# A change to a kernel

A Trainium2 kernel in raw Bass. Each change is traced through the code before it is run; then its result is given, and at the end why.

## The inputs

The reference program's inputs, by name, type and shape:

~~~text
r_dense_t: float32 [512, 256]
ids: int32 [512, 26]
tbl_0: float32 [1000, 64]
tbl_1: float32 [12500, 64]
tbl_2: float32 [1250, 64]
tbl_3: float32 [12500, 64]
tbl_4: float32 [12500, 64]
tbl_5: float32 [125000, 64]
tbl_6: float32 [1000, 64]
tbl_7: float32 [12500, 64]
tbl_8: float32 [1000, 64]
tbl_9: float32 [12500, 64]
tbl_10: float32 [125000, 64]
tbl_11: float32 [1250, 64]
tbl_12: float32 [1250, 64]
tbl_13: float32 [1250, 64]
tbl_14: float32 [1250, 64]
tbl_15: float32 [1000, 64]
tbl_16: float32 [1250, 64]
tbl_17: float32 [12500, 64]
tbl_18: float32 [1000, 64]
tbl_19: float32 [12500, 64]
tbl_20: float32 [12500, 64]
tbl_21: float32 [1000, 64]
tbl_22: float32 [1000, 64]
tbl_23: float32 [125000, 64]
tbl_24: float32 [1000, 64]
tbl_25: float32 [1250, 64]
W_top1: float32 [768, 512]
b_top1: float32 [512]
W_top2: float32 [512, 256]
b_top2: float32 [256]
W_top3: float32 [256, 1]
L0_rec_Wd: float32 [128, 256]
L0_rec_gd: float32 [128]
L0_rec_bd: float32 [128]
L0_rec_Ws: float32 [128, 64]
L0_rec_gs: float32 [128]
L0_rec_bs: float32 [128]
L0_rec_Wsi: float32 [32, 26]
L0_rec_gsi: float32 [32]
L0_rec_bsi: float32 [32]
L0_rec_Wl: float32 [512, 528]
L0_rec_gl: float32 [512]
L0_rec_bl: float32 [512]
~~~

## The kernel

This version passes the check below. Parts that the changes do not touch are left out, as marked.

~~~python
from contextlib import ExitStack
import numpy as np
import concourse.bass as bass
from concourse import mybir
ALU = mybir.AluOpType
ACT = mybir.ActivationFunctionType
AX = mybir.AxisListType
F32 = mybir.dt.float32
I32 = mybir.dt.int32
P = 128
BATCH = 512
TILES = BATCH // P
NT = 26
D = 64
E = 128
PROJ = 32
HALVES = 2
HALF = P // HALVES
GATHERS = HALF * NT // P
BLOCKS = 4
BS = HALF // BLOCKS
MB = HALVES * BS
COLS = BS * PROJ
SLOTS = PROJ + 2
ZC = PROJ + 1
DENSE = 256
DK = DENSE // P
MAXD = 512
DIMS = 384
ZK = DIMS // P
H1 = 512
H2 = 256
EPS = 1e-5
PAIR_CHUNKS = 5
FEATS = PAIR_CHUNKS + 1
AUX = P - PROJ
SX, ONE = AUX - 2, AUX - 1
def new_gathers(j):
    first = -(-j * BS * NT // P)
    return range(first, -(-(j + 1) * BS * NT // P))
def block_gathers(j):
    out = []
    for i in range(GATHERS):
        lo = max(i * P // NT, j * BS)
        hi = min(((i + 1) * P - 1) // NT, (j + 1) * BS - 1)
        if lo <= hi:
            out.append((i, lo - j * BS, hi - lo + 1))
    return out
SPREADS = [(j, i, lo, n) for j in range(BLOCKS) for i, lo, n in block_gathers(j)]
SPREAD_AT = np.concatenate([[0], np.cumsum([n for _, _, _, n in SPREADS])]).astype(int)
def pair_chunks():
    def rect(js, lo):
        return [(j, i) for j in js for i in range(lo[0], lo[1])]
    return [rect(range(0, 4), (0, 32)), rect(range(4, 8), (0, 32)), rect(range(8, 16), (8, 24)),
            rect(range(16, 24), (16, 32)), rect(list(range(8, 16)) + list(range(24, 32)), (24, 32))]
def columns(widths):
    at, out = 0, {}
    for name, w in widths:
        out[name] = (at, at + w)
        at += w
    return out, at
VEC, VECS = columns([("gs", 1), ("gd", 1), ("bd", 1), ("gl", ZK), ("bl", ZK), ("b1", H1 // P), ("b2", H2 // P),
                     ("w3", H2 // P), ("gi", 5), ("bi", 5), ("gj", 5), ("bj", 5)])
CON, CONS = columns([("ident", P), ("centre", P), ("pick_i", 5 * PROJ), ("pick_j", 5 * PROJ), ("is_x", 5),
                     ("not_x", 5), ("spread", int(SPREAD_AT[-1]))])
def build(nc, table, ids, offsets, dense, consts, vecs, bs_row, wd_t, ws2, wsi_rep, wl_t, w1_t, w2_t, out):
    with ExitStack() as ctx:
        def sb(name, shape, dt=F32):
            return ctx.enter_context(nc.sbuf_tensor(name, shape, dt))
        def sem(name):
            return ctx.enter_context(nc.semaphore(name))
        banks = [ctx.enter_context(nc.psum_tensor(f"bank{i}", [P, 512], F32)) for i in range(8)]
        turn_ps, gram_ps, spread_ps, wide_ps, pair_ps = banks[0:3] + banks[6:8]
# ... lines 74 to 95 left out
        w2 = sb("w2", [P, H1 // P, H2])
# ... lines 97 to 121 left out
        sq = sb("sq", [E, MB, PROJ])
        var_p = sb("var_p", [E, MB])
# ... lines 124 to 128 left out
        packed = sb("packed", [P, 3, P])
        feats_t = sb("feats_t", [P, FEATS, P])
        z_stats = sb("z_stats", [P, 6])
        z_mv = sb("z_mv", [P, 2])
        z_std_sb = sb("z_std_sb", [P, 1])
        z_rstd = sb("z_rstd", [P, 1])
        z_n = sb("z_n", [P, DIMS])
        z_t = sb("z_t", [P, ZK, P])
        h1_dense = sb("h1_dense", [P, H1 // P, BATCH])
        h1_sum = sb("h1_sum", [P, H1 // P, P])
        h1_t = sb("h1_t", [P, H1 // P, P])
        h2_t = sb("h2_t", [P, H2 // P, P])
        y_row = sb("y_row", [1, BATCH])
        s_ids, s_con, s_vec, s_ws, s_wsi, s_bs, s_dense, s_wd, s_wl, s_w12, s_out = map(sem, (
            "s_ids", "s_con", "s_vec", "s_ws", "s_wsi", "s_bs", "s_dense", "s_wd", "s_wl", "s_w12", "s_out"))
        s_rows = [sem(f"s_rows{g}") for g in range(TILES * BLOCKS)]
        s_ids_sum, s_ids_t, s_idx = map(sem, ("s_ids_sum", "s_ids_t", "s_idx"))
        s_zeroed_w, s_w1d, s_hd_ps, s_hd, s_h1_sum = map(sem, ("s_zeroed_w", "s_w1d", "s_hd_ps", "s_hd", "s_h1_sum"))
        s_zeroed, s_ws_ps, s_ws_c, s_gram_ps, s_gram = map(sem, ("s_zeroed", "s_ws_ps", "s_ws_c", "s_gram_ps", "s_gram"))
        s_ws_cg, s_proj_ps, s_proj_w = map(sem, ("s_ws_cg", "s_proj_ps", "s_proj_w"))
        s_wsi_mean, s_wsi_m, s_wsi_c, s_spread, s_shift_ps, s_shift = map(sem, (
            "s_wsi_mean", "s_wsi_m", "s_wsi_c", "s_spread", "s_shift_ps", "s_shift"))
        s_pair_v, s_aux_ij, s_aux_w, s_wl_aux_ps, s_wl_aux, s_wl_g = map(sem, (
            "s_pair_v", "s_aux_ij", "s_aux_w", "s_wl_aux_ps", "s_wl_aux", "s_wl_g"))
        s_dt_ps, s_dt, s_x_ps, s_x_stats, s_x_mv, s_x_std, s_x_rstd, s_x_n, s_xt_ps, s_xt, s_xs_ps, s_xs = map(sem, (
            "s_dt_ps", "s_dt", "s_x_ps", "s_x_stats", "s_x_mv", "s_x_std", "s_x_rstd", "s_x_n", "s_xt_ps", "s_xt",
            "s_xs_ps", "s_xs"))
        s_turn, s_emb_t, s_gram_rows, s_prod, s_var_e, s_var_c, s_std_e, s_rstd_e, s_emb_n = map(sem, (
            "s_turn", "s_emb_t", "s_gram_rows", "s_prod", "s_var_e", "s_var_c", "s_std_e", "s_rstd_e", "s_emb_n"))
        s_spread_ps, s_spr, s_proj, s_sq, s_var_p, s_std_p, s_rstd_p, s_terms, s_pair_ps, s_pairs = map(sem, (
            "s_spread_ps", "s_spr", "s_proj", "s_sq", "s_var_p", "s_std_p", "s_rstd_p", "s_terms",
            "s_pair_ps", "s_pairs"))
        s_packed = sem("s_packed")
        s_feats, s_ft_ps, s_ft, s_wide, s_z_stats, s_z_mv, s_z_std, s_z_rstd, s_z_n, s_zt_ps, s_zt = map(sem, (
            "s_feats", "s_ft_ps", "s_ft", "s_wide", "s_z_stats", "s_z_mv", "s_z_std", "s_z_rstd", "s_z_n", "s_zt_ps",
            "s_zt"))
        s_h1_ps, s_h1, s_h2_ps, s_h2, s_y_ps, s_y = map(sem, ("s_h1_ps", "s_h1", "s_h2_ps", "s_h2", "s_y_ps", "s_y"))
        def c(name):
            a, b = CON[name]
            return con[:, a:b]
        def v(name, k=0):
            a = VEC[name][0] + k
            return vec[:, a:a + 1]
        ident = c("ident")
        BLOCKS_ALL = TILES * BLOCKS
        FINISH = BLOCKS - 1 + 4
        LAST = BLOCKS * (TILES - 1) + FINISH + 3
        block = ctx.enter_context(nc.Block())
        @block.sync
        def _(sp):
            sp.dma_start(ids_raw[:], ids).then_inc(s_ids, 16)
            sp.dma_start(ids_off[:], offsets).then_inc(s_ids, 16)
            sp.dma_start(con[:], consts).then_inc(s_con, 16)
            sp.dma_start(ws_sb[:], ws2).then_inc(s_ws, 16)
            sp.dma_start(wsi_raw[:], wsi_rep.rearrange("i p c -> p i c")).then_inc(s_wsi, 16)
            sp.dma_start(vec[:], vecs).then_inc(s_vec, 16)
            sp.dma_start(dense_sb[:], dense.rearrange("t p c -> p t c")).then_inc(s_dense, 16)
            sp.dma_start(wd[:], wd_t.rearrange("(k p) e -> p k e", p=P)).then_inc(s_wd, 16)
            sp.dma_start(w1[:, ZK:ZK + DK, :], w1_t[DIMS:, :].rearrange("(k p) o -> p k o", p=P)).then_inc(s_w1d, 16)
            sp.wait_ge(s_zeroed_w, 4)
            sp.dma_start(proj_w[D:D + 1, 0, :], bs_row).then_inc(s_bs, 16)
            sp.dma_start(proj_w[0:1, 1, :], bs_row).then_inc(s_bs, 16)
            sp.dma_start(wl[:, 0:PAIR_CHUNKS, :], wl_t.rearrange("(k p) o -> p k o", p=P)).then_inc(s_wl, 16)
            sp.dma_start(w1[:, 0:ZK, :], w1_t[0:DIMS, :].rearrange("(k p) o -> p k o", p=P)).then_inc(s_w12, 16)
            sp.dma_start(w2[:], w2_t.rearrange("(k p) o -> p k o", p=P)).then_inc(s_w12, 16)
            sp.wait_ge(s_y, TILES)
            sp.dma_start(out, y_row[:]).then_inc(s_out, 16)
            sp.wait_ge(s_out, 16)
        @block.gpsimd
        def _(pool):
            pool.memset(ones[:], 1.0).then_inc(s_zeroed, 1)
            pool.memset(eps[:], EPS).then_inc(s_zeroed, 1)
            pool.memset(terms[:, :, :, 0:1], 1.0).then_inc(s_zeroed, 1)
            pool.memset(feats[:, 0:SX], 0.0).then_inc(s_zeroed, 1)
            pool.memset(feats[:, ONE:ONE + 1], 1.0).then_inc(s_zeroed, 1)
            pool.memset(aux_w[:], 0.0).then_inc(s_zeroed, 1)
            pool.wait_ge(s_idx, 1)
            for t in range(TILES):
                for j in range(BLOCKS):
                    for i in new_gathers(j):
                        for h in range(HALVES):
                            at = (t * HALVES + h) * GATHERS + i
                            pool.indirect_dma_start(
                                emb[:, t, i, h * D:(h + 1) * D], None, table,
                                bass.IndirectOffsetOnAxis(ap=idx[:, at:at + 1], axis=0),
                            ).then_inc(s_rows[t * BLOCKS + j], 16)
        @block.tensor
        def _(pe):
            pe.wait_ge(s_con, 16)
            pe.wait_ge(s_ids_sum, 1)
            n = TILES * HALVES * GATHERS
            pe.transpose(turn_ps[:, 0:n], ids_sum[:], ident[0:n, 0:n]).then_inc(s_ids_t, 1)
            pe.wait_ge(s_ws, 16)
            pe.matmul(gram_ps[:, 0:P], c("centre"), ws_sb[:], start=True, stop=True).then_inc(s_ws_ps, 1)
            pe.wait_ge(s_ws_c, 1)
            pe.matmul(spread_ps[:, 0:P], ws_c[:], ws_c[:], start=True, stop=True).then_inc(s_gram_ps, 1)
            pe.wait_ge(s_ws_cg, 1)
            pe.transpose(proj_ps[0][:, 0:P], ws_cg[:], ident).then_inc(s_proj_ps, 1)
# ... lines 227 to 246 left out
            def dense_layer1(m):
                pe.wait_ge(s_w1d, 16)
                if m >= 2:
                    pe.wait_ge(s_hd, m - 1)
                for k in range(DK):
                    last = pe.matmul(proj_ps[1 + m % 2][:], w1[:, ZK + k, m * P:(m + 1) * P], dense_t[:, :, k, :],
                                     start=(k == 0), stop=(k == DK - 1))
                last.then_inc(s_hd_ps, 1)
            dense_layer1(0)
            dense_layer1(1)
            for t in range(TILES):
                pe.wait_ge(s_x_n, t + 1)
                last = pe.transpose(wide_ps[:, t * P:(t + 1) * P], x_n[:, t, :], ident)
            last.then_inc(s_xt_ps, 1)
            def sum_x():
                pe.wait_ge(s_xt, 1)
                pe.wait_ge(s_shift, 1)
                for t in range(TILES):
                    last = pe.matmul(pair_ps[:, t:t + 1], x_t[:, t, :], ones[:, 0:1], start=True, stop=True)
                last.then_inc(s_xs_ps, 1)
            def aux_weights():
                pe.wait_ge(s_wl, 16)
                pe.wait_ge(s_aux_w, 3)
                for k in range(PAIR_CHUNKS):
                    last = pe.matmul(wide_ps[:], aux_w[:, k, :], wl[:, k, :], start=(k == 0),
                                     stop=(k == PAIR_CHUNKS - 1))
                last.then_inc(s_wl_aux_ps, 1)
            def turn_free(g):
                pe.wait_ge(s_emb_t, g)
                t, j = divmod(g - 2 - FINISH, BLOCKS)
                if t >= 0 and j == 0:
                    pe.wait_ge(s_ft, 2 * (t + 1))
                if t >= 0 and j == 2:
                    pe.wait_ge(s_zt, t + 1)
                if t >= 0 and j == 3:
                    pe.wait_ge(s_y, t + 1)
            def turn(g):
                t, j = divmod(g, BLOCKS)
                pe.wait_ge(s_rows[g], 16 * HALVES * len(new_gathers(j)))
                if g == 0:
                    pe.wait_ge(s_idx, 1)
                if g:
                    turn_free(g)
                for n, i in enumerate(new_gathers(j)):
                    last = pe.transpose(turn_ps[:, n * P:(n + 1) * P], emb[:, t, i, :], ident)
                last.then_inc(s_turn, 1)
            def gram_rows(g):
                pe.wait_ge(s_emb_t, g + 1)
                if g == 0:
                    pe.wait_ge(s_gram, 2)
                if g:
                    pe.wait_ge(s_prod, g)
                for n, _ in enumerate(new_gathers(g % BLOCKS)):
                    last = pe.matmul(gram_ps[:, n * P:(n + 1) * P], emb_t[:, g % 2, n * P:(n + 1) * P], gram[:],
                                     start=True, stop=True)
                last.then_inc(s_gram_rows, 1)
            def spread_rows(g):
                t, j = divmod(g, BLOCKS)
                pe.wait_ge(s_emb_n, g + 1)
                if g == 0:
                    pe.wait_ge(s_spread, len(SPREADS))
                if g:
                    pe.wait_ge(s_spr, HALVES * g)
                mine = [k for k, s in enumerate(SPREADS) if s[0] == j]
                for k in mine:
                    _, i, lo, n = SPREADS[k]
                    last = pe.matmul(spread_ps[:, lo * PROJ:(lo + n) * PROJ], emb_n[:, t % 2, i, :],
                                     spread[:, SPREAD_AT[k]:SPREAD_AT[k + 1], :], start=(k == mine[0]),
                                     stop=(k == mine[-1]), skip_group_check=True)
                last.then_inc(s_spread_ps, 1)
            def project(g):
                if g == 0:
                    pe.wait_ge(s_hd, H1 // P)
                    pe.wait_ge(s_bs, 32)
                    pe.wait_ge(s_shift, 2 * HALVES)
                    pe.wait_ge(s_x_n, TILES)
                for h in range(HALVES):
                    n = HALVES * g + h
                    pe.wait_ge(s_spr, n + 1)
                    if n >= 3:
                        pe.wait_ge(s_terms, n - 2)
                    pe.matmul(proj_ps[n % 3][:], proj_w[:, h, :], spr[:, g % 2, h, :], start=True, stop=True)\
                      .then_inc(s_proj, 1)
            def pair(g):
                pe.wait_ge(s_terms, HALVES * (g + 1))
                if g == 0:
                    pe.wait_ge(s_xs, 1)
                if g:
                    pe.wait_ge(s_pairs, g)
                for m in range(MB):
                    q, b = divmod(m, MB // 4)
                    last = pe.matmul(pair_ps[PROJ * q:PROJ * (q + 1), b * ZC:(b + 1) * ZC],
                                     terms[:, g % 2, m, 2:SLOTS], terms[:, g % 2, m, 0:ZC], start=True, stop=True,
                                     tile_position=(0, PROJ * q))
                last.then_inc(s_pair_ps, 1)
            def turn_feats(t, part):
                pe.wait_ge(s_feats, t + 1)
                if part == 0:
                    pe.wait_ge(s_emb_t, min(4 * t + FINISH + 2, BLOCKS_ALL))
                if part:
                    pe.wait_ge(s_ft, 2 * t + 1)
                if part == 0:
                    pe.wait_ge(s_packed, t + 1)
                parts = [feats[:, P:2 * P], feats[:, 2 * P:3 * P], packed[:, 0, :], packed[:, 1, :], packed[:, 2, :],
                         feats[:, 0:P]]
                for n, k in enumerate((range(0, 4), range(4, FEATS))[part]):
                    last = pe.transpose(turn_ps[:, n * P:(n + 1) * P], parts[k], ident)
                last.then_inc(s_ft_ps, 1)
            def wide(t):
                pe.wait_ge(s_ft, 2 * (t + 1))
                if t == 0:
                    pe.wait_ge(s_wl_g, PAIR_CHUNKS)
                    pe.wait_ge(s_wl_aux, 1)
                if t:
                    pe.wait_ge(s_h1_sum, t)
                for k in range(FEATS):
                    last = pe.matmul(wide_ps[:], feats_t[:, k, :], wl[:, k, :], start=(k == 0), stop=(k == FEATS - 1))
                last.then_inc(s_wide, 1)
            def turn_z(t):
                pe.wait_ge(s_z_n, t + 1)
                pe.wait_ge(s_emb_t, min(4 * t + FINISH + 4, BLOCKS_ALL))
                pe.wait_ge(s_ft, 2 * (t + 1))
                for k in range(ZK):
                    last = pe.transpose(turn_ps[:, k * P:(k + 1) * P], z_n[:, k * P:(k + 1) * P], ident)
                last.then_inc(s_zt_ps, 1)
            def layer1(t):
                pe.wait_ge(s_zt, t + 1)
                if t == 0:
                    pe.wait_ge(s_w12, 32)
                for m in range(H1 // P):
                    for k in range(ZK):
                        last = pe.matmul(wide_ps[:, m * P:(m + 1) * P], w1[:, k, m * P:(m + 1) * P], z_t[:, k, :],
                                         start=(k == 0), stop=(k == ZK - 1))
                last.then_inc(s_h1_ps, 1)
            def layer2(t):
                pe.wait_ge(s_h1, t + 1)
                pe.wait_ge(s_emb_t, min(4 * t + FINISH + 5, BLOCKS_ALL))
                pe.wait_ge(s_zt, t + 1)
                for m in range(H2 // P):
                    for k in range(H1 // P):
                        last = pe.matmul(turn_ps[:, m * P:(m + 1) * P], w2[:, k, m * P:(m + 1) * P], h1_t[:, k, :],
                                         start=(k == 0), stop=(k == H1 // P - 1))
                last.then_inc(s_h2_ps, 1)
            def layer3(t):
                pe.wait_ge(s_h2, t + 1)
                for k in range(H2 // P):
                    last = pe.matmul(turn_ps[0:1, 2 * P:3 * P], v("w3", k), h2_t[:, k, :],
                                     start=(k == 0), stop=(k == H2 // P - 1))
                last.then_inc(s_y_ps, 1)
            turn(0)
            dense_layer1(2)
            sum_x()
            dense_layer1(3)
            for s in range(LAST + 1):
                t, j = divmod(s - FINISH, BLOCKS)
                if s < BLOCKS_ALL:
                    gram_rows(s)
                if s + 1 < BLOCKS_ALL:
                    turn(s + 1)
                if 0 <= s - 1 < BLOCKS_ALL:
                    spread_rows(s - 1)
                if t >= 0 and j == 2:
                    turn_z(t)
                if t >= 0 and j == 3:
                    layer2(t)
                if 0 <= s - 2 < BLOCKS_ALL:
                    project(s - 2)
                if s == 3:
                    aux_weights()
                if t >= 0 and j == 0:
                    turn_feats(t, 0)
                if t >= 0 and j == 1:
                    wide(t)
                if t >= 0 and j == 2:
                    layer1(t)
                if t >= 0 and j == 3:
                    layer3(t)
                if 0 <= s - 3 < BLOCKS_ALL:
                    pair(s - 3)
                if t >= 0 and j == 0:
                    turn_feats(t, 1)
        @block.scalar
        def _(act):
            act.wait_ge(s_ws_ps, 1)
            act.copy(ws_c[:], gram_ps[:, 0:P]).then_inc(s_ws_c, 1)
            act.wait_ge(s_gram_ps, 1)
            act.wait_ge(s_zeroed_w, 4)
            for h in range(HALVES):
                a = slice(h * D, (h + 1) * D)
# ... lines 436 to 451 left out
            act.wait_ge(s_x_mv, TILES)
            act.activation(x_std[:], x_mv[:, :, 1], ACT.Sqrt, bias=eps[:]).then_inc(s_x_std, 1)
            def copy_dense_layer1(m):
                act.wait_ge(s_hd_ps, m + 1)
                act.activation(h1_dense[:, m, :], proj_ps[1 + m % 2][:], ACT.Identity, bias=v("b1", m)).then_inc(s_hd, 1)
            copy_dense_layer1(0)
            copy_dense_layer1(1)
            act.wait_ge(s_xt_ps, 1)
            act.activation(x_t[:], wide_ps[:].rearrange("e (t b) -> e t b", b=P), ACT.Identity, bias=v("bd"),
                           scale=v("gd")).then_inc(s_xt, 1)
            def copy_sums():
                act.wait_ge(s_xs_ps, 1)
                act.copy(x_sum[:], pair_ps[:, 0:TILES]).then_inc(s_xs, 1)
            def copy_aux():
                act.wait_ge(s_wl_aux_ps, 1)
                act.copy(wl[:, PAIR_CHUNKS, :], wide_ps[:]).then_inc(s_wl_aux, 1)
            def copy_turned(g):
                act.wait_ge(s_turn, g + 1)
                if g >= 2:
                    act.wait_ge(s_gram_rows, g - 1)
                n = len(new_gathers(g % BLOCKS)) * P
                act.copy(emb_t[:, g % 2, 0:n], turn_ps[:, 0:n]).then_inc(s_emb_t, 1)
            def copy_spread(g):
                act.wait_ge(s_spread_ps, g + 1)
                if g >= 2:
                    act.wait_ge(s_proj, HALVES * (g - 1))
                for h in range(HALVES):
                    a = slice(h * D, (h + 1) * D)
                    act.copy(spr[a, g % 2, h, :], spread_ps[a, :]).then_inc(s_spr, 1)
            def row_std(g):
                act.wait_ge(s_var_c, g + 1)
                if g:
                    act.wait_ge(s_rstd_e, g)
                n = HALVES * len(new_gathers(g % BLOCKS))
                act.activation(std_e[:, 0:n], var_c[:, 0:n], ACT.Sqrt, bias=eps[:]).then_inc(s_std_e, 1)
            def proj_std(g):
                act.wait_ge(s_var_p, g + 1)
                if g:
                    act.wait_ge(s_rstd_p, g)
                act.activation(std_p[:], var_p[:], ACT.Sqrt, bias=eps[:], scale=1.0 / PROJ).then_inc(s_std_p, 1)
            def z_std(t):
                act.wait_ge(s_z_mv, t + 1)
                act.activation(z_std_sb[:], z_mv[:, 1:2], ACT.Sqrt, bias=eps[:]).then_inc(s_z_std, 1)
            def squares(g):
                if g:
                    act.wait_ge(s_var_p, g)
                for h in range(HALVES):
                    n = HALVES * g + h
                    act.wait_ge(s_proj, n + 1)
                    act.activation(sq[:, h * BS:(h + 1) * BS, :],
                                   proj_ps[n % 3][:].rearrange("e (b p) -> e b p", p=PROJ), ACT.Square)\
                       .then_inc(s_sq, 1)
            def copy_pairs(g):
                t, j = divmod(g, BLOCKS)
                act.wait_ge(s_pair_ps, g + 1)
                if j == 0 and t:
                    act.wait_ge(s_feats, t)
                n = MB // 4
                act.copy(pairs[:, :, j * n:(j + 1) * n].rearrange("p j b -> p b j"),
                         pair_ps[:, 0:n * ZC].rearrange("p (b j) -> p b j", j=ZC)).then_inc(s_pairs, 1)
            def pack_pairs(t):
                act.wait_ge(s_feats, t + 1)
                if t:
                    act.wait_ge(s_ft_ps, 2 * t)
                grid = feats[:, P:AUX + ZC * PROJ].rearrange("b (j i) -> b j i", i=PROJ)
                act.copy(packed[:, 0, :].rearrange("b (j i) -> b j i", i=16), grid[:, 8:16, 8:24])
                act.copy(packed[:, 1, :].rearrange("b (j i) -> b j i", i=16), grid[:, 16:24, 16:32])
                act.copy(packed[:, 2, :].rearrange("b (a j i) -> b a j i", a=2, i=8),
                         grid[:, 8:, 24:32].rearrange("b (a j) i -> b a j i", j=8)[:, 0::2]).then_inc(s_packed, 1)
            def copy_feats(t, part):
                act.wait_ge(s_ft_ps, 2 * t + part + 1)
                if part == 0 and t:
                    act.wait_ge(s_wide, t)
                a, b = ((0, 4), (4, FEATS))[part]
                act.copy(feats_t[:, a:b, :], turn_ps[:, 0:(b - a) * P].rearrange("p (k b) -> p k b", b=P))\
                   .then_inc(s_ft, 1)
            def scale_z(t):
                act.wait_ge(s_zt_ps, t + 1)
                if t:
                    act.wait_ge(s_h1_ps, t)
                for k in range(ZK):
                    last = act.activation(z_t[:, k, :], turn_ps[:, k * P:(k + 1) * P], ACT.Identity,
                                          bias=v("bl", k), scale=v("gl", k))
                last.then_inc(s_zt, 1)
            def relu1(t):
                act.wait_ge(s_h1_sum, t + 1)
                if t:
                    act.wait_ge(s_h2_ps, t)
                act.activation(h1_t[:], h1_sum[:], ACT.Relu).then_inc(s_h1, 1)
            def relu2(t):
                act.wait_ge(s_h2_ps, t + 1)
                if t:
                    act.wait_ge(s_y_ps, t)
                for m in range(H2 // P):
                    last = act.activation(h2_t[:, m, :], turn_ps[:, m * P:(m + 1) * P], ACT.Relu, bias=v("b2", m))
                last.then_inc(s_h2, 1)
            def copy_y(t):
                act.wait_ge(s_y_ps, t + 1)
                src = turn_ps[0:1, 2 * P:3 * P].rearrange("o (h q j b) -> o h j q b", h=2, q=2, j=BLOCKS)
                dst = y_row[0:1, t * P:(t + 1) * P].rearrange("o (h j q b) -> o h j q b", h=2, q=2, j=BLOCKS)
                for h in range(2):
                    last = act.copy(dst[:, h], src[:, h])
                last.then_inc(s_y, 1)
            copy_turned(0)
            copy_dense_layer1(2)
            copy_sums()
            copy_dense_layer1(3)
            for s in range(LAST + 1):
                t, j = divmod(s - FINISH, BLOCKS)
                if t >= 0 and j == 0:
                    pack_pairs(t)
                if s + 1 < BLOCKS_ALL:
                    copy_turned(s + 1)
                if 0 <= s - 1 < BLOCKS_ALL:
                    copy_spread(s - 1)
                if t >= 0 and j == 2:
                    scale_z(t)
                if t >= 0 and j == 3:
                    relu2(t)
                if s < BLOCKS_ALL:
                    row_std(s)
                if 0 <= s - 2 < BLOCKS_ALL:
                    squares(s - 2)
                if s == 3:
                    copy_aux()
                if t >= 0 and j == 0:
                    copy_feats(t, 0)
                if 0 <= s - 2 < BLOCKS_ALL:
                    proj_std(s - 2)
                if t >= 0 and j == 1:
                    z_std(t)
                if t >= 0 and j == 2:
                    relu1(t)
                if t >= 0 and j == 3:
                    copy_y(t)
                if 0 <= s - 3 < BLOCKS_ALL:
                    copy_pairs(s - 3)
                if t >= 0 and j == 0:
                    copy_feats(t, 1)
        @block.vector
        def _(dve):
            dve.memset(gram[:], 0.0).then_inc(s_zeroed_w, 1)
            dve.memset(proj_w[:], 0.0).then_inc(s_zeroed_w, 1)
            dve.memset(spr[D:P, :, 0, :], 0.0).then_inc(s_zeroed_w, 1)
            dve.memset(spr[0:D, :, 1, :], 0.0).then_inc(s_zeroed_w, 1)
            dve.wait_ge(s_ids, 32)
            dve.tensor_tensor(ids_sum[:], ids_raw[:], ids_off[:], ALU.add).then_inc(s_ids_sum, 1)
            dve.wait_ge(s_ids_t, 1)
            dve.tensor_copy(idx[:], turn_ps[:, 0:TILES * HALVES * GATHERS]).then_inc(s_idx, 1)
            dve.wait_ge(s_vec, 16)
            dve.wait_ge(s_ws_c, 1)
            dve.tensor_scalar(ws_cg[:], ws_c[:], v("gs"), None, ALU.mult).then_inc(s_ws_cg, 1)
            dve.wait_ge(s_wsi, 16)
            dve.tensor_reduce(wsi_mean[:], wsi_raw[:], AX.X, ALU.add).then_inc(s_wsi_mean, 1)
            dve.wait_ge(s_wsi_mean, 1)
            dve.tensor_scalar(wsi_m[:], wsi_mean[:], 1.0 / PROJ, None, ALU.mult).then_inc(s_wsi_m, 1)
# ... lines 608 to 629 left out
            def pair_weights():
                a, b = VEC["gj"]
                dve.tensor_tensor(gj0[:], vec[:, a:b], c("not_x"), ALU.mult).then_inc(s_pair_v, 1)
                a, b = VEC["bj"]
                dve.tensor_tensor(bj[:], vec[:, a:b], c("not_x"), ALU.mult).then_inc(s_pair_v, 1)
                dve.wait_ge(s_pair_v, 2)
                dve.tensor_tensor(gj[:], gj0[:], c("is_x"), ALU.add).then_inc(s_pair_v, 1)
                dve.wait_ge(s_pair_v, 3)
                a, b = VEC["gi"]
                dve.tensor_tensor(gij[:], vec[:, a:b], gj[:], ALU.mult).then_inc(s_pair_v, 1)
                dve.wait_ge(s_zeroed, 6)
                for k in range(PAIR_CHUNKS):
                    pick_i = c("pick_i")[:, k * PROJ:(k + 1) * PROJ]
                    pick_j = c("pick_j")[:, k * PROJ:(k + 1) * PROJ]
                    dve.tensor_scalar(aux_i[:, k, :], pick_i, v("gi", k), bj[:, k:k + 1], ALU.mult, ALU.mult)
                    dve.tensor_scalar(aux_j[:, k, :], pick_j, v("bi", k), gj[:, k:k + 1], ALU.mult, ALU.mult)\
                       .then_inc(s_aux_ij, 1)
                dve.wait_ge(s_aux_ij, PAIR_CHUNKS)
                a, b = VEC["bi"]
                dve.tensor_tensor(aux_w[:, :, AUX:P], aux_i[:], aux_j[:], ALU.add).then_inc(s_aux_w, 1)
                dve.tensor_tensor(aux_w[:, :, SX], vec[:, a:b], c("is_x"), ALU.mult).then_inc(s_aux_w, 1)
                dve.scalar_tensor_tensor(aux_w[:, :, ONE], vec[:, a:b], float(E), bj[:], ALU.mult, ALU.mult)\
                   .then_inc(s_aux_w, 1)
            def scale_wl():
                dve.wait_ge(s_pair_v, 4)
                dve.wait_ge(s_wl_aux_ps, 1)
                for k in range(PAIR_CHUNKS):
                    dve.tensor_scalar(wl[:, k, :], wl[:, k, :], gij[:, k:k + 1], None, ALU.mult).then_inc(s_wl_g, 1)
            def row_variances(g):
                t, j = divmod(g, BLOCKS)
                rows = new_gathers(j)
                w = len(rows)
                e = emb[:, t, rows[0]:rows[0] + w, :]
                dve.wait_ge(s_gram_rows, g + 1)
                dve.tensor_tensor(prod[:, 0:w * P].rearrange("p (i c) -> p i c", c=P),
                                  gram_ps[:, 0:w * P].rearrange("p (i c) -> p i c", c=P), e, ALU.mult)\
                   .then_inc(s_prod, 1)
                dve.wait_ge(s_prod, g + 1)
                dve.tensor_reduce(var_e[:, 0:2 * w], prod[:, 0:w * P].rearrange("p (n d) -> p n d", d=D), AX.X,
                                  ALU.add).then_inc(s_var_e, 1)
                dve.wait_ge(s_var_e, g + 1)
                if g:
                    dve.wait_ge(s_std_e, g)
                dve.tensor_scalar(var_c[:, 0:2 * w], var_e[:, 0:2 * w], 0.0, None, ALU.max).then_inc(s_var_c, 1)
            def normalise_rows(g):
                t, j = divmod(g, BLOCKS)
                rows = new_gathers(j)
                w = len(rows)
                e = emb[:, t, rows[0]:rows[0] + w, :]
                dve.wait_ge(s_std_e, g + 1)
                dve.reciprocal(rstd_e[:, 0:2 * w], std_e[:, 0:2 * w]).then_inc(s_rstd_e, 1)
                dve.wait_ge(s_rstd_e, g + 1)
                if t >= 2:
                    dve.wait_ge(s_spread_ps, (t - 1) * BLOCKS)
                dve.tensor_tensor(emb_n[:, t % 2, rows[0]:rows[0] + w, :].rearrange("p i (h d) -> p (i h) d", d=D),
                                  e.rearrange("p i (h d) -> p (i h) d", d=D),
                                  rstd_e[:, 0:2 * w].unsqueeze(2).to_broadcast([P, 2 * w, D]), ALU.mult)\
                   .then_inc(s_emb_n, 1)
            def normalise_proj(g):
                t, j = divmod(g, BLOCKS)
                dve.wait_ge(s_sq, HALVES * (g + 1))
                dve.tensor_reduce(var_p[:], sq[:], AX.X, ALU.add).then_inc(s_var_p, 1)
                if g >= 2:
                    dve.wait_ge(s_pair_ps, g - 1)
                if g == 0:
                    dve.wait_ge(s_xt, 1)
                x = x_t[:, t, :].rearrange("e (q j b) -> e q j b", q=4, j=BLOCKS)[:, :, j, :]
                dve.tensor_copy(terms[:, g % 2, :, 1].rearrange("e (q b) -> e q b", q=4), x)
                dve.wait_ge(s_std_p, g + 1)
                dve.reciprocal(rstd_p[:], std_p[:]).then_inc(s_rstd_p, 1)
                dve.wait_ge(s_rstd_p, g + 1)
                for h in range(HALVES):
                    a = slice(h * BS, (h + 1) * BS)
                    dve.tensor_tensor(terms[:, g % 2, a, 2:SLOTS],
                                      proj_ps[(HALVES * g + h) % 3][:].rearrange("e (b p) -> e b p", p=PROJ),
                                      rstd_p[:, a].unsqueeze(2).to_broadcast([E, BS, PROJ]), ALU.mult)\
                       .then_inc(s_terms, 1)
            def turn_pairs(t):
                dve.wait_ge(s_pairs, BLOCKS * (t + 1))
                if t:
                    dve.wait_ge(s_ft_ps, 2 * t)
                dve.tensor_copy(feats[:, SX:SX + 1], x_sum[:, t:t + 1])
                dve.transpose(feats[:, AUX:AUX + ZC * PROJ], pairs[:].rearrange("p j b -> p (j b)")).then_inc(s_feats, 1)
            def normalise_z(t):
                dve.wait_ge(s_wide, t + 1)
                dve.bn_stats(z_stats[:], wide_ps[:]).then_inc(s_z_stats, 1)
                dve.wait_ge(s_z_stats, t + 1)
                dve.bn_aggr(z_mv[:], z_stats[:]).then_inc(s_z_mv, 1)
                dve.wait_ge(s_z_mv, t + 1)
                dve.wait_ge(s_z_std, t + 1)
                dve.reciprocal(z_rstd[:], z_std_sb[:]).then_inc(s_z_rstd, 1)
                dve.wait_ge(s_z_rstd, t + 1)
                if t:
                    dve.wait_ge(s_zt_ps, t)
                dve.tensor_scalar(z_n[:], wide_ps[:, 0:DIMS], z_mv[:, 0:1], z_rstd[:], ALU.subtract, ALU.mult)\
                   .then_inc(s_z_n, 1)
            def add_dense(t):
                dve.wait_ge(s_h1_ps, t + 1)
                if t == 0:
                    dve.wait_ge(s_hd, H1 // P)
                if t:
                    dve.wait_ge(s_h1, t)
                dve.tensor_tensor(h1_sum[:], wide_ps[:].rearrange("p (m b) -> p m b", b=P),
                                  h1_dense[:, :, t * P:(t + 1) * P], ALU.add).then_inc(s_h1_sum, 1)
            for s in range(LAST + 1):
                t, j = divmod(s - FINISH, BLOCKS)
                if t >= 0 and j == 0:
                    turn_pairs(t)
                if s < BLOCKS_ALL:
                    row_variances(s)
                    normalise_rows(s)
                if s == 1:
                    pair_weights()
                if 0 <= s - 2 < BLOCKS_ALL:
                    normalise_proj(s - 2)
                if s == 4:
                    scale_wl()
                if t >= 0 and j == 1:
                    normalise_z(t)
                if t >= 0 and j == 2:
                    add_dense(t)
def layout(inputs):
    tables = [np.asarray(inputs[f"tbl_{k}"]) for k in range(NT)]
    get = {k: np.asarray(a) for k, a in inputs.items() if not k.startswith("tbl_")}
    a = {"table": np.concatenate(tables, axis=0)}
    first = np.concatenate([[0], np.cumsum([x.shape[0] for x in tables])])[:NT]
    n = TILES * HALVES * GATHERS
    a["ids"] = get["ids"].reshape(n, P)
    a["offsets"] = np.tile(first, BATCH).reshape(n, P).astype(np.float32)
    a["dense"] = get["r_dense_t"].reshape(TILES, 2, BLOCKS, 2, 8, DENSE).transpose(0, 1, 3, 2, 4, 5)\
        .reshape(TILES, P, DENSE)
    a["wd_t"] = get["L0_rec_Wd"].T
    a["ws2"] = np.concatenate([get["L0_rec_Ws"]] * 2, axis=1)
    a["wsi_rep"] = np.tile(get["L0_rec_Wsi"].T, (HALF, 1)).reshape(GATHERS, P, PROJ)
    a["bs_row"] = get["L0_rec_bs"].reshape(1, E)
    chunks = pair_chunks()
    wl_t = get["L0_rec_Wl"].T
    packed = np.zeros((PAIR_CHUNKS, P, MAXD), np.float32)
    con = np.zeros((P, CONS), np.float32)
    vec = np.zeros((P, VECS), np.float32)
    def cols(name, k=0, w=1):
        return slice(CON[name][0] + k * w, CON[name][0] + (k + 1) * w)
    for k, chunk in enumerate(chunks):
        i = np.array([x[1] for x in chunk])
        j = np.array([x[0] for x in chunk])
        live = i >= j
        packed[k, live] = wl_t[(i * (i + 1) // 2 + j)[live]]
        con[np.arange(P), CON["pick_i"][0] + k * PROJ + i] = 1.0
        y = j >= 1
        con[np.arange(P)[y], CON["pick_j"][0] + k * PROJ + j[y] - 1] = 1.0
        con[:, CON["is_x"][0] + k] = ~y
        con[:, CON["not_x"][0] + k] = y
        for name, src, at in (("gi", "gsi", i), ("bi", "bsi", i), ("gj", "gsi", np.maximum(j - 1, 0)),
                              ("bj", "bsi", np.maximum(j - 1, 0))):
            vec[:, VEC[name][0] + k] = get[f"L0_rec_{src}"][at]
    a["wl_t"] = packed.reshape(PAIR_CHUNKS * P, MAXD)
    con[:, CON["ident"][0]:CON["ident"][1]] = np.eye(P)
    con[:, CON["centre"][0]:CON["centre"][1]] = np.eye(P) - 1.0 / P
    for k, (j, i, lo, m) in enumerate(SPREADS):
        sample = (i * P + np.arange(P)) // NT - j * BS - lo
        ok = (sample >= 0) & (sample < m)
        con[np.arange(P)[ok], CON["spread"][0] + SPREAD_AT[k] + sample[ok]] = 1.0
    for name, src, w in (("gs", "L0_rec_gs", 1), ("gd", "L0_rec_gd", 1), ("bd", "L0_rec_bd", 1),
                         ("gl", "L0_rec_gl", ZK), ("bl", "L0_rec_bl", ZK), ("b1", "b_top1", H1 // P),
                         ("b2", "b_top2", H2 // P), ("w3", "W_top3", H2 // P)):
        vec[:, VEC[name][0]:VEC[name][1]] = get[src].reshape(-1, P)[:w].T
    a["consts"], a["vecs"] = con, vec
    w_top1 = get["W_top1"]
    a["w1_t"] = np.concatenate([w_top1[0:DIMS], w_top1[MAXD:]], axis=0)
    a["w2_t"] = get["W_top2"]
    return a
_INS = ["table", "ids", "offsets", "dense", "consts", "vecs", "bs_row", "wd_t", "ws2", "wsi_rep", "wl_t", "w1_t", "w2_t"]
def kernel(**inputs):
# ... lines 803 to 808 left out
    for name in _INS:
        a = arrays[f"in_{name}"]
        args.append(nc.dram_tensor(f"in_{name}", a.shape, mybir.dt.from_np(a.dtype), kind="ExternalInput").ap())
    out = nc.dram_tensor("out_y", (1, BATCH), F32, kind="ExternalOutput").ap()
# ... lines 813 to 816 left out
~~~

## The check

Each version is built for the chip and then run in the instruction-level simulator with its race detector on. The run must end, and the outputs must be finite and agree with the reference within bounds. A version can fail by a data race, a semaphore race, a deadlock, NaN or inf, wrong values, a read of memory that it has not written, or a refusal by the build. The simulator fills memory that was never written with NaN and refuses most reads of bytes that still belong to an earlier tile.

## Change 1, to the kernel above

~~~diff
--- before.py
+++ after.py
@@ -159,9 +159,9 @@
             "s_spread_ps", "s_spr", "s_proj", "s_sq", "s_var_p", "s_std_p", "s_rstd_p", "s_terms",
             "s_pair_ps", "s_pairs"))
         s_packed = sem("s_packed")
-        s_feats, s_ft_ps, s_ft, s_wide, s_z_stats, s_z_mv, s_z_std, s_z_rstd, s_z_n, s_zt_ps, s_zt = map(sem, (
+        s_feats, s_ft_ps, s_ft, s_wide, s_z_stats, s_z_mv, s_z_std, s_z_rstd, s_z_n, s_zt_ps, s_z_t = map(sem, (
             "s_feats", "s_ft_ps", "s_ft", "s_wide", "s_z_stats", "s_z_mv", "s_z_std", "s_z_rstd", "s_z_n", "s_zt_ps",
-            "s_zt"))
+            "s_z_t"))
         s_h1_ps, s_h1, s_h2_ps, s_h2, s_y_ps, s_y = map(sem, ("s_h1_ps", "s_h1", "s_h2_ps", "s_h2", "s_y_ps", "s_y"))
         def c(name):
             a, b = CON[name]
@@ -172,7 +172,7 @@
         ident = c("ident")
         BLOCKS_ALL = TILES * BLOCKS
         FINISH = BLOCKS - 1 + 4
-        LAST = BLOCKS * (TILES - 1) + FINISH + 3
+        LAST = BLOCKS * (TILES - 1) + FINISH + 4
         block = ctx.enter_context(nc.Block())
         @block.sync
         def _(sp):
@@ -276,10 +276,8 @@
                 t, j = divmod(g - 2 - FINISH, BLOCKS)
                 if t >= 0 and j == 0:
                     pe.wait_ge(s_ft, 2 * (t + 1))
-                if t >= 0 and j == 2:
-                    pe.wait_ge(s_zt, t + 1)
                 if t >= 0 and j == 3:
-                    pe.wait_ge(s_y, t + 1)
+                    pe.wait_ge(s_z_t, ZK * (t + 1))
             def turn(g):
                 t, j = divmod(g, BLOCKS)
                 pe.wait_ge(s_rows[g], 16 * HALVES * len(new_gathers(j)))
@@ -352,45 +350,45 @@
                 for n, k in enumerate((range(0, 4), range(4, FEATS))[part]):
                     last = pe.transpose(turn_ps[:, n * P:(n + 1) * P], parts[k], ident)
                 last.then_inc(s_ft_ps, 1)
-            def wide(t):
-                pe.wait_ge(s_ft, 2 * (t + 1))
-                if t == 0:
-                    pe.wait_ge(s_wl_g, PAIR_CHUNKS)
-                    pe.wait_ge(s_wl_aux, 1)
-                if t:
-                    pe.wait_ge(s_h1_sum, t)
-                for k in range(FEATS):
+            def wide(t, part):
+                if part == 0:
+                    pe.wait_ge(s_ft, 2 * (t + 1))
+                    if t == 0:
+                        pe.wait_ge(s_wl_g, PAIR_CHUNKS)
+                        pe.wait_ge(s_wl_aux, 1)
+                    if t:
+                        pe.wait_ge(s_y, t)
+                for k in range(part * FEATS // 2, (part + 1) * FEATS // 2):
                     last = pe.matmul(wide_ps[:], feats_t[:, k, :], wl[:, k, :], start=(k == 0), stop=(k == FEATS - 1))
-                last.then_inc(s_wide, 1)
+                if part:
+                    last.then_inc(s_wide, 1)
             def turn_z(t):
                 pe.wait_ge(s_z_n, t + 1)
-                pe.wait_ge(s_emb_t, min(4 * t + FINISH + 4, BLOCKS_ALL))
+                pe.wait_ge(s_emb_t, min(4 * t + FINISH + 5, BLOCKS_ALL))
                 pe.wait_ge(s_ft, 2 * (t + 1))
                 for k in range(ZK):
                     last = pe.transpose(turn_ps[:, k * P:(k + 1) * P], z_n[:, k * P:(k + 1) * P], ident)
                 last.then_inc(s_zt_ps, 1)
             def layer1(t):
-                pe.wait_ge(s_zt, t + 1)
                 if t == 0:
                     pe.wait_ge(s_w12, 32)
-                for m in range(H1 // P):
-                    for k in range(ZK):
+                for k in range(ZK):
+                    pe.wait_ge(s_z_t, ZK * t + k + 1)
+                    for m in range(H1 // P):
                         last = pe.matmul(wide_ps[:, m * P:(m + 1) * P], w1[:, k, m * P:(m + 1) * P], z_t[:, k, :],
-                                         start=(k == 0), stop=(k == ZK - 1))
+                                         start=(k == 0 and m == 0), stop=(k == ZK - 1), skip_group_check=True)
                 last.then_inc(s_h1_ps, 1)
             def layer2(t):
                 pe.wait_ge(s_h1, t + 1)
-                pe.wait_ge(s_emb_t, min(4 * t + FINISH + 5, BLOCKS_ALL))
-                pe.wait_ge(s_zt, t + 1)
                 for m in range(H2 // P):
                     for k in range(H1 // P):
-                        last = pe.matmul(turn_ps[:, m * P:(m + 1) * P], w2[:, k, m * P:(m + 1) * P], h1_t[:, k, :],
+                        last = pe.matmul(wide_ps[:, m * P:(m + 1) * P], w2[:, k, m * P:(m + 1) * P], h1_t[:, k, :],
                                          start=(k == 0), stop=(k == H1 // P - 1))
                 last.then_inc(s_h2_ps, 1)
             def layer3(t):
                 pe.wait_ge(s_h2, t + 1)
                 for k in range(H2 // P):
-                    last = pe.matmul(turn_ps[0:1, 2 * P:3 * P], v("w3", k), h2_t[:, k, :],
+                    last = pe.matmul(wide_ps[0:1, 2 * P:3 * P], v("w3", k), h2_t[:, k, :],
                                      start=(k == 0), stop=(k == H2 // P - 1))
                 last.then_inc(s_y_ps, 1)
             turn(0)
@@ -405,25 +403,25 @@
                     turn(s + 1)
                 if 0 <= s - 1 < BLOCKS_ALL:
                     spread_rows(s - 1)
-                if t >= 0 and j == 2:
+                if 0 <= t < TILES and j == 3:
                     turn_z(t)
-                if t >= 0 and j == 3:
-                    layer2(t)
+                if t >= 1 and j == 0:
+                    layer2(t - 1)
                 if 0 <= s - 2 < BLOCKS_ALL:
                     project(s - 2)
                 if s == 3:
                     aux_weights()
-                if t >= 0 and j == 0:
+                if t >= 1 and j == 0:
+                    layer3(t - 1)
+                if 0 <= t < TILES and j == 0:
                     turn_feats(t, 0)
-                if t >= 0 and j == 1:
-                    wide(t)
-                if t >= 0 and j == 2:
+                if t >= 0 and j in (1, 2):
+                    wide(t, j - 1)
+                if t >= 0 and j == 3:
                     layer1(t)
-                if t >= 0 and j == 3:
-                    layer3(t)
                 if 0 <= s - 3 < BLOCKS_ALL:
                     pair(s - 3)
-                if t >= 0 and j == 0:
+                if 0 <= t < TILES and j == 0:
                     turn_feats(t, 1)
         @block.scalar
         def _(act):
@@ -530,9 +528,8 @@
                 if t:
                     act.wait_ge(s_h1_ps, t)
                 for k in range(ZK):
-                    last = act.activation(z_t[:, k, :], turn_ps[:, k * P:(k + 1) * P], ACT.Identity,
-                                          bias=v("bl", k), scale=v("gl", k))
-                last.then_inc(s_zt, 1)
+                    act.activation(z_t[:, k, :], turn_ps[:, k * P:(k + 1) * P], ACT.Identity,
+                                   bias=v("bl", k), scale=v("gl", k)).then_inc(s_z_t, 1)
             def relu1(t):
                 act.wait_ge(s_h1_sum, t + 1)
                 if t:
@@ -543,11 +540,11 @@
                 if t:
                     act.wait_ge(s_y_ps, t)
                 for m in range(H2 // P):
-                    last = act.activation(h2_t[:, m, :], turn_ps[:, m * P:(m + 1) * P], ACT.Relu, bias=v("b2", m))
+                    last = act.activation(h2_t[:, m, :], wide_ps[:, m * P:(m + 1) * P], ACT.Relu, bias=v("b2", m))
                 last.then_inc(s_h2, 1)
             def copy_y(t):
                 act.wait_ge(s_y_ps, t + 1)
-                src = turn_ps[0:1, 2 * P:3 * P].rearrange("o (h q j b) -> o h j q b", h=2, q=2, j=BLOCKS)
+                src = wide_ps[0:1, 2 * P:3 * P].rearrange("o (h q j b) -> o h j q b", h=2, q=2, j=BLOCKS)
                 dst = y_row[0:1, t * P:(t + 1) * P].rearrange("o (h j q b) -> o h j q b", h=2, q=2, j=BLOCKS)
                 for h in range(2):
                     last = act.copy(dst[:, h], src[:, h])
@@ -558,35 +555,35 @@
             copy_dense_layer1(3)
             for s in range(LAST + 1):
                 t, j = divmod(s - FINISH, BLOCKS)
-                if t >= 0 and j == 0:
+                if 0 <= t < TILES and j == 0:
                     pack_pairs(t)
                 if s + 1 < BLOCKS_ALL:
                     copy_turned(s + 1)
+                if s < BLOCKS_ALL:
+                    row_std(s)
                 if 0 <= s - 1 < BLOCKS_ALL:
                     copy_spread(s - 1)
-                if t >= 0 and j == 2:
+                if t >= 0 and j == 3:
                     scale_z(t)
-                if t >= 0 and j == 3:
-                    relu2(t)
-                if s < BLOCKS_ALL:
-                    row_std(s)
+                if t >= 1 and j == 0:
+                    relu2(t - 1)
                 if 0 <= s - 2 < BLOCKS_ALL:
                     squares(s - 2)
                 if s == 3:
                     copy_aux()
-                if t >= 0 and j == 0:
+                if t >= 1 and j == 0:
+                    copy_y(t - 1)
+                if 0 <= t < TILES and j == 0:
                     copy_feats(t, 0)
+                if t >= 0 and j == 2:
+                    z_std(t)
                 if 0 <= s - 2 < BLOCKS_ALL:
                     proj_std(s - 2)
-                if t >= 0 and j == 1:
-                    z_std(t)
-                if t >= 0 and j == 2:
-                    relu1(t)
-                if t >= 0 and j == 3:
-                    copy_y(t)
                 if 0 <= s - 3 < BLOCKS_ALL:
                     copy_pairs(s - 3)
-                if t >= 0 and j == 0:
+                if t >= 0 and j == 3:
+                    relu1(t)
+                if 0 <= t < TILES and j == 0:
                     copy_feats(t, 1)
         @block.vector
         def _(dve):
@@ -685,10 +682,13 @@
                                   e.rearrange("p i (h d) -> p (i h) d", d=D),
                                   rstd_e[:, 0:2 * w].unsqueeze(2).to_broadcast([P, 2 * w, D]), ALU.mult)\
                    .then_inc(s_emb_n, 1)
+            def proj_variances(g):
+                dve.wait_ge(s_sq, HALVES * (g + 1))
+                if g:
+                    dve.wait_ge(s_std_p, g)
+                dve.tensor_reduce(var_p[:], sq[:], AX.X, ALU.add).then_inc(s_var_p, 1)
             def normalise_proj(g):
                 t, j = divmod(g, BLOCKS)
-                dve.wait_ge(s_sq, HALVES * (g + 1))
-                dve.tensor_reduce(var_p[:], sq[:], AX.X, ALU.add).then_inc(s_var_p, 1)
                 if g >= 2:
                     dve.wait_ge(s_pair_ps, g - 1)
                 if g == 0:
@@ -710,12 +710,12 @@
                     dve.wait_ge(s_ft_ps, 2 * t)
                 dve.tensor_copy(feats[:, SX:SX + 1], x_sum[:, t:t + 1])
                 dve.transpose(feats[:, AUX:AUX + ZC * PROJ], pairs[:].rearrange("p j b -> p (j b)")).then_inc(s_feats, 1)
-            def normalise_z(t):
+            def z_variances(t):
                 dve.wait_ge(s_wide, t + 1)
                 dve.bn_stats(z_stats[:], wide_ps[:]).then_inc(s_z_stats, 1)
                 dve.wait_ge(s_z_stats, t + 1)
                 dve.bn_aggr(z_mv[:], z_stats[:]).then_inc(s_z_mv, 1)
-                dve.wait_ge(s_z_mv, t + 1)
+            def normalise_z(t):
                 dve.wait_ge(s_z_std, t + 1)
                 dve.reciprocal(z_rstd[:], z_std_sb[:]).then_inc(s_z_rstd, 1)
                 dve.wait_ge(s_z_rstd, t + 1)
@@ -733,20 +733,25 @@
                                   h1_dense[:, :, t * P:(t + 1) * P], ALU.add).then_inc(s_h1_sum, 1)
             for s in range(LAST + 1):
                 t, j = divmod(s - FINISH, BLOCKS)
-                if t >= 0 and j == 0:
+                if 0 <= s - 3 < BLOCKS_ALL:
+                    proj_variances(s - 3)
+                if t >= 0 and j == 3:
+                    normalise_z(t)
+                if 0 <= t < TILES and j == 0:
                     turn_pairs(t)
                 if s < BLOCKS_ALL:
                     row_variances(s)
+                if 0 <= s - 3 < BLOCKS_ALL:
+                    normalise_proj(s - 3)
+                if s < BLOCKS_ALL:
                     normalise_rows(s)
                 if s == 1:
                     pair_weights()
-                if 0 <= s - 2 < BLOCKS_ALL:
-                    normalise_proj(s - 2)
                 if s == 4:
                     scale_wl()
-                if t >= 0 and j == 1:
-                    normalise_z(t)
                 if t >= 0 and j == 2:
+                    z_variances(t)
+                if t >= 0 and j == 3:
                     add_dense(t)
 def layout(inputs):
     tables = [np.asarray(inputs[f"tbl_{k}"]) for k in range(NT)]
~~~

### Trace

1. The diff, hunk by hunk.
- Semaphore `s_zt` becomes `s_z_t`; `LAST` gains 1.
- `turn_free`: the j==2 wait goes; j==3 waits `s_z_t`, not `s_y` (bank `turn_ps`).
- `wide` splits into two parts in `wide_ps` and waits `s_y`; `turn_z` waits one more `s_emb_t`.
- `layer1`: k outermost, one start, per-k waits.
- `layer2`, `layer3`, `relu2`, `copy_y` move from `turn_ps` to `wide_ps`; `layer2` loses two waits.
- PE and ACT schedules: turn_z, layer1, scale_z, relu1 at j=3; layer2, layer3, relu2, copy_y in the next tile's j=0; `row_std` earlier; `z_std` at j=2.
- `scale_z` increments `s_z_t` per k.
- DVE: `proj_variances` split out, `normalise_proj` at s-3, z work split into `z_variances` and `normalise_z`, whose wait on `s_z_mv` goes.

2. Loop limits. FINISH = 7 and LAST = 12+7+4 = 23, so s runs 0..23. s=7 gives (0,0), s=22 gives (3,3), s=23 gives (4,0). At s=23 the `t < TILES` guards stop turn_feats, pack_pairs, turn_pairs and copy_feats. `layer2(3)`, `relu2(3)`, `layer3(3)` and `copy_y(3)` run. j=1, 2, 3 never occur with t=4. `s_y` reaches 4, so the final `sp.wait_ge(s_y, TILES)` is met.

3. `turn_ps`: can PE overwrite data ACT still reads? At s=10, `turn(11)` comes first, then `turn_z(0)` waits `s_emb_t` >= 12, which is `copy_turned(11)`, and `s_ft` >= 2. `turn(12)` at s=11 has g-9 = 3, hence (0,3), and waits `s_z_t` >= 3: all three reads by `scale_z(0)`. `turn(11)` no longer needs the j==2 wait because turn_z now follows it. For t=1, `turn(16)` does not exist, so what protects `turn_feats(2,0)` at s=15? `layer1(1)` at s=14 on the same queue has waited for `s_z_t` >= 3+2+1 = 6. At t=3, `turn_z(3)` waits `s_ft` >= 8. The bank is covered.

4. `wide_ps`, tile 0 to tile 1. `wide(0,·)` runs at s=8, 9. `z_variances` waits `s_wide` 1; `normalise_z` reads the bank at s=10 and raises `s_z_n`. `turn_z(0)` waits for that before `layer1(0)` overwrites it. `add_dense` waits `s_h1_ps`; `relu1` waits `s_h1_sum`; `layer2(0)` at s=11 waits `s_h1` 1, so the DVE read is behind it. `relu2` waits `s_h2_ps`; `layer3` waits `s_h2`; `copy_y` waits `s_y_ps`; `wide(1,0)` at s=12 waits `s_y` >= 1. Each change of engine in the bank has a semaphore, so no bank conflict arises. The dropped `s_h1_sum` wait is implied by that chain. The waits dropped from `layer2` guarded only `turn_ps`.

5. Does `layer1` accumulate correctly with one start? The output covers 128 partitions, so per the Trainium skill's PSUM page the k=0, m=0 start clears the bits of the whole bank. At k=0, m=1..3 the columns are disjoint and their bits clear, so they overwrite; k=1, 2 add. Nothing else writes that bank meanwhile. The same page makes `layer3`'s start harmless: it clears bits, not data, and `relu2` has read already. `wide` starts only at k=0 in part 0 (k 0..2) and stops at k=5 in part 1; intervening matmuls use other banks, and the next holder waits for `s_wide`. `feats_t` is rewritten only after `copy_feats` waits `s_wide`.

6. `z_t` and `s_z_t`. `layer1(t)` waits 3t+k+1, matching the per-k increments from one engine. `scale_z(t)` waits `s_h1_ps` t before overwriting. No printed line still uses `s_zt`. Some lines are left out (74 to 128 in part, 227 to 246, 436 to 451, 608 to 629); nothing is assumed of them.

7. The removed `dve.wait_ge(s_z_mv, t + 1)`: is `z_mv` read stale? `normalise_z` waits `s_z_std` t+1, raised by ACT after it waited `s_z_mv` t+1. That orders bn_aggr before the read. `z_std_sb` is rewritten only after `s_z_mv` t+1, issued after DVE had waited for the preceding `s_z_rstd`.

8. `var_p` and `sq`. `proj_variances(g)` now runs ahead of the `s_std_p` wait inside normalise_proj; its own `s_std_p` >= g covers `proj_std(g-1)`'s read. `squares(g)` waits `s_var_p` g. `terms` keeps `s_pair_ps` g-1. `proj_ps`: n waits `s_terms` n-2, so occupant n-3 is consumed; squares of it precede through `s_sq`.

9. Deadlock, ordinary step s. ACT ends step s-1 with `proj_std(s-3)`, waiting for `proj_variances(s-3)` in DVE step s. DVE must first finish step s-1: `normalise_rows(s-1)` needs `row_std(s-1)`, earlier in ACT's step; `normalise_proj(s-4)` needs `proj_std(s-4)` of ACT step s-2. No cycle. PE's `project(s-2)`, n=2s-3, needs `s_terms` 2s-5, the first half of `normalise_proj(s-3)` in DVE step s, behind `row_variances(s)`, whose `gram_rows(s)` PE issues first. `proj_std(s-2)` also needs that step's `s_rstd_p`, reachable.

10. Deadlock, finishing steps. j=2, s=9: `z_std(0)` precedes `proj_std(7)` and needs `z_variances(0)` at the end of DVE step 9, hence `wide(0,1)`, behind `project(7)`, which needs terms of `normalise_proj(6)`: already reachable. j=3, s=10: `normalise_z(0)` needs that `z_std`; then turn_z, scale_z, layer1 and add_dense follow; `row_std(10)`, ahead of scale_z, needs only DVE row work. `relu1` comes after `copy_pairs(7)`, which needs `pair(7)`, after layer1: reachable. j=0, s=11: `turn_pairs(1)` needs `copy_pairs(7)` at ACT step 10, after `proj_std(8)`, fed by `proj_variances(8)` placed before turn_pairs. `relu2(0)` and `copy_y(0)` interleave with layer2, project, layer3 in matching order. `copy_feats(1,1)` needs only proj_variances at the head of DVE step 12 plus `pair(8)`.

11. Drain. `proj_std(15)` at s=17 gets `proj_variances(15)` at s=18; `pair(15)` and `copy_pairs(15)` run at s=18, giving `s_pairs` 16 for `turn_pairs(3)` at s=19. `relu1(3)` at s=22 feeds `layer2(3)` at s=23. All counts are met.

12. Weighing: no fault stands. The riskiest new access is `turn_feats(t,0)` for t of 2 or 3, overwriting `turn_ps` after `scale_z(t-1)` with no wait of its own; `pe.wait_ge(s_z_t, ZK * t + k + 1)` in the preceding layer1 closes it. The forecast is that the version passes.

Verdict before the run: it passes the check (chance of passing: 94 in 100).

### Result

The version passed the check.

## Why change 1 passed

A near version deadlocked:

~~~text
DeadlockException: Deadlock detected!
simulate(): machine quiescent with 7 timeline(s) still parked — deadlock:
  Core 0: DVE waits for ACT, ACT waits for DVE.
  Core 0: DVE is stuck at I-2309 (Reciprocal, kernel.py:720): s_z_std (Sem193) is 0 and must be >= 1. ACT I-1795 (Activation, kernel.py:492) would add 1, but comes 2 instructions after I-1792, where ACT is stuck; 3 more instructions would add to it.
  Core 0: ACT is stuck at I-1792 (EventSemaphore, just before kernel.py:489): s_var_p (Sem180) is 7 and must be >= 8. DVE I-2314 (TensorReduce, kernel.py:689) would add 1, but comes 3 instructions after I-2309, where DVE is stuck; 8 more instructions would add to it.
[cut]
~~~

From that version to this one:

~~~diff
--- before.py
+++ after.py
@@ -576,8 +576,8 @@
                 if 0 <= t < TILES and j == 0:
                     copy_feats(t, 0)
+                if t >= 0 and j == 2:
+                    z_std(t)
                 if 0 <= s - 2 < BLOCKS_ALL:
                     proj_std(s - 2)
-                if t >= 0 and j == 2:
-                    z_std(t)
                 if 0 <= s - 3 < BLOCKS_ALL:
                     copy_pairs(s - 3)
@@ -711,10 +711,10 @@
                 dve.tensor_copy(feats[:, SX:SX + 1], x_sum[:, t:t + 1])
                 dve.transpose(feats[:, AUX:AUX + ZC * PROJ], pairs[:].rearrange("p j b -> p (j b)")).then_inc(s_feats, 1)
-            def normalise_z(t):
+            def z_variances(t):
                 dve.wait_ge(s_wide, t + 1)
                 dve.bn_stats(z_stats[:], wide_ps[:]).then_inc(s_z_stats, 1)
                 dve.wait_ge(s_z_stats, t + 1)
                 dve.bn_aggr(z_mv[:], z_stats[:]).then_inc(s_z_mv, 1)
-                dve.wait_ge(s_z_mv, t + 1)
+            def normalise_z(t):
                 dve.wait_ge(s_z_std, t + 1)
                 dve.reciprocal(z_rstd[:], z_std_sb[:]).then_inc(s_z_rstd, 1)
@@ -736,4 +736,6 @@
                 if 0 <= s - 3 < BLOCKS_ALL:
                     proj_variances(s - 3)
+                if t >= 0 and j == 3:
+                    normalise_z(t)
                 if 0 <= t < TILES and j == 0:
                     turn_pairs(t)
@@ -749,5 +751,5 @@
                     scale_wl()
                 if t >= 0 and j == 2:
-                    normalise_z(t)
+                    z_variances(t)
                 if t >= 0 and j == 3:
                     add_dense(t)
~~~

The place most likely to break was the ring between DVE and ACT around `z_std` and `proj_std`. In the near version `normalise_z(0)` closed DVE step 9 and waited there for `s_z_std` 1. ACT step 9 issued `proj_std(7)` before `z_std(0)`; it needed `s_var_p` 8, but `proj_variances(7)` opens DVE step 10, behind the blocked `normalise_z`. The message shows this: `s_var_p` is 7 and must be >= 8, `s_z_std` is 0, and the missing TensorReduce I-2314 lies behind I-2309.

The passing version breaks the ring twice. `z_std(t)` is issued before `proj_std(s - 2)`, so at s=9 it needs only `s_z_mv` 1. DVE step 9 ends with `z_variances(0)`, which waits for no ACT result of that step, and `normalise_z(0)` moves to step 10, after `proj_variances(7)`. By the code either edit alone would likely remove this cycle; not run.

The deciding rule comes from the code and the message: each engine here meets its waits in program order, so a wait must not stand ahead of an increment that the other engine needs before it can meet that wait. The dropped `dve.wait_ge(s_z_mv, t + 1)` is covered, because `z_std` waits for `s_z_mv` before raising `s_z_std`.

On a chip. No chip run of this version is shown, and a pass in the simulator leaves that open.

The trace in hindsight. Step 10 decided it: it puts `z_std(0)` before `proj_std(7)` and `z_variances(0)` at the end of DVE step 9, which is the ring the near version closed. Step 7 closes the dropped wait.

Step 9 is false in "ACT ends step s-1 with `proj_std(s-3)`": `copy_pairs(s-4)` follows it, and `relu1` at j=3. Step 10 is false in "`copy_feats(1,1)` needs only proj_variances at the head of DVE step 12 plus `pair(8)`": it also waits for `s_ft_ps` 4, from `turn_feats(1,1)`, which PE issues after `pair(8)`. Neither closes a cycle. Step 12 is false in "with no wait of its own": `turn_feats(t, 0)` waits for `s_packed` t+1, which ACT raises in `pack_pairs(t)`, issued after `scale_z(t-1)`; the wait in `layer1` covers the same reuse.

The other-banks claim in step 5 rests partly on the left-out assignment of `proj_ps`. The pass settles, for the simulator, the doubts over deadlock and over `turn_ps` and `wide_ps` reuse.

To carry over. When a software pipeline moves one stage a step later, check on every engine that no wait in a step stands ahead of work whose result another engine needs before it can meet that wait; run the finishing steps, such as s=9 here, by hand.
